# A change to a kernel

A Trainium2 kernel in raw Bass. Each change is traced through the code before it is run; then its result is given, and at the end why.

## The inputs

From the reference program:

~~~python
kernel_name = 'mk_adaln_d1_jaxref_r8_660649'
_drawn_inputs = setup_inputs
def setup_inputs(seed: int=0):
    np.random.seed(seed)
    _w = jnp.asarray
    def _L0_attn_setup():
        import jax, jax.numpy as jnp
        import numpy as np
        B, L, C = (4, 128, 128)
        H = 8
        D = C // H
        MAX_SAMPLES = 32
        HALF_S = MAX_SAMPLES // 2
        S = 2 * HALF_S + 1
        K = 64
        MAX_FREQ = 16.0
        MIN_FREQ = 1.0
        def _silu(v):
            return v * jax.nn.sigmoid(v)
        key = jax.random.key(seed)
        ks = jax.random.split(key, 6)
        x = jax.random.normal(ks[0], (B, L, C), dtype=jnp.float32)
        wave_w = jax.random.normal(ks[1], (2 * H, C), dtype=jnp.float32) * 0.02
        wave_b = jnp.zeros((2 * H,), dtype=jnp.float32)
        kernel_w = jax.random.normal(ks[2], (H * K, C), dtype=jnp.float32) * (0.1 / np.sqrt(C))
        kernel_b = jnp.zeros((H * K,), dtype=jnp.float32)
        out_w = jax.random.normal(ks[3], (C, C), dtype=jnp.float32) * (0.1 / np.sqrt(C))
        return {'x': x, 'wave_w': wave_w, 'wave_b': wave_b, 'kernel_w': kernel_w, 'kernel_b': kernel_b, 'out_w': out_w}
    _L0_attn_in = _L0_attn_setup()
    def _L0_ffn_setup():
        import jax, jax.numpy as jnp
        import numpy as np
        TOP_K = 2
        key = jax.random.key(seed)
        ks = jax.random.split(key, 5)
        B, S, H, E = (2, 128, 128, 8)
        return {'hidden_states': jax.random.normal(ks[0], (B, S, H), dtype=jnp.float32), 'router_w': jax.random.normal(ks[1], (E, H), dtype=jnp.float32) * 0.02, 'router_b': jax.random.normal(ks[2], (E,), dtype=jnp.float32) * 0.02, 'expert_w': jax.random.normal(ks[3], (E, H, H), dtype=jnp.float32) * 0.02, 'expert_b': jax.random.normal(ks[4], (E, H), dtype=jnp.float32) * 0.02}
    _L0_ffn_in = _L0_ffn_setup()
    _L0_c = _w((lambda *s: np.random.randn(*s).astype(np.float32) * 0.05)(16, 128))
    _L0_wmod = _w((lambda *s: np.random.randn(*s).astype(np.float32) * 0.05)(128, 6 * 128) * 128 ** (-0.5))
    _d = {'L0_attn_x': _L0_attn_in['x'], 'L0_attn_wave_w': _L0_attn_in['wave_w'], 'L0_attn_wave_b': _L0_attn_in['wave_b'], 'L0_attn_kernel_w': _L0_attn_in['kernel_w'], 'L0_attn_kernel_b': _L0_attn_in['kernel_b'], 'L0_attn_out_w': _L0_attn_in['out_w'], 'L0_ffn_router_w': _L0_ffn_in['router_w'], 'L0_ffn_router_b': _L0_ffn_in['router_b'], 'L0_ffn_expert_w': _L0_ffn_in['expert_w'], 'L0_ffn_expert_b': _L0_ffn_in['expert_b'], 'L0_c': _L0_c, 'L0_wmod': _L0_wmod}
    _x0 = _d['L0_attn_x']
    _d['L0_attn_x'] = jax.random.normal(jax.random.fold_in(jax.random.key(seed), 1), (16, 256, 128), dtype=_x0.dtype)
    del _x0
    return _d
def setup_inputs(seed=0):
    import zlib
    import numpy as np
    out = dict(_drawn_inputs(seed))
    spreads = {'L0_attn_wave_b': (0.0, 0.8), 'L0_attn_kernel_b': (0.0, 0.8)}
    factors = {'L0_attn_wave_w': 8.0,
     'L0_attn_kernel_w': 8.0,
     'L0_attn_out_w': 8.0,
     'L0_ffn_router_b': 2.758,
     'L0_ffn_expert_b': 8.0}
    for name, (base, spread) in spreads.items():
        noise = np.random.default_rng([zlib.crc32(name.encode()), seed]).standard_normal(out[name].shape)
        drawn = base * np.exp(spread * noise) if base else spread * noise
        out[name] = jnp.asarray(drawn.astype(out[name].dtype))
    for name, factor in factors.items():
        out[name] = (out[name] * factor).astype(out[name].dtype)
    return out
~~~

## The kernel

This version passes the check below. Parts that the changes do not touch are left out, as marked.

~~~python
from contextlib import ExitStack
import numpy as np
import concourse.bass as bass
from concourse import mybir
ALU = mybir.AluOpType
ACT = mybir.ActivationFunctionType
AX = mybir.AxisListType
F32 = mybir.dt.float32
BF16 = mybir.dt.bfloat16
I16 = mybir.dt.int16
P = 128
B, L, C = 16, 256, 128
LT = L // P
H, D = 8, 16
S, HALF = 33, 16
E = 8
EPS = 1e-5
NP = 3
NW = H * S
HG = 3
NG = -(-H // HG)
UNITS = ((0, 1),) + tuple((i, 2) for i in range(1, B - 1, 2)) + ((B - 1, 1),)
NU = len(UNITS)
BT = 2 * LT
BLK = 6
# ... lines 26 to 28 left out
NGRID = 50
WIDE = 64
ROWS = H + 1
RW = ROWS * S
MW = NB * BLK
END, FAR = 19, 10
# ... lines 35 to 37 left out
def constants():
# ... lines 39 to 46 left out
    pad = np.zeros(END - FAR, np.float32)
    ends = np.stack([np.concatenate([-s[:END], s[S - FAR:], pad]), np.concatenate([s[S - END:], -s[:FAR], pad])])
    sign = np.array([[-1.0, 1.0], [1.0, -1.0]], np.float32)
    edge = np.array([[1.0, 2.0 - L], [2.0 - L, 1.0]], np.float32)
    for name, v in (("ends", ends), ("sign", sign), ("edge", edge)):
        c[name] = np.broadcast_to(np.tile(v.reshape(LT, -1), (BT // LT, 1)).reshape(1, -1), (P, v.size * BT // LT)).astype(np.float32)
    c["lcol"] = (np.arange(P)[:, None] + P * (np.arange(BT)[None, :] % LT)).astype(np.float32)
    c["erow"] = np.broadcast_to(np.arange(NP * E, dtype=np.float32) % E, (P, NP * E)).copy()
    c["pmask"] = (np.arange(NP * E)[:, None] // E == np.arange(NP)[None, :]).astype(np.float32)
    bits = np.repeat(np.array([1 << k for k, _, _ in STAGES], np.int16), NGRID)
# ... lines 57 to 63 stand in the diff
    "experts": (NP * E, [("eb", C), ("pmask", NP)]),
}
def build(nc, t):
    ctx = ExitStack()
    with ctx:
# ... lines 69 to 72 left out
        def sem(name):
            return ctx.enter_context(nc.semaphore(name))
        packs, at = {}, {}
# ... lines 76 to 83 left out
        ident, xrow, off, lcol, erow = (at[n] for n in ("ident", "xrow", "off", "lcol", "erow"))
        ends = at["ends"].rearrange("p (a s) -> p a s", s=2 * END)
        sign, edge = (at[n].rearrange("p (a e) -> p a e", e=2) for n in ("sign", "edge"))
        jcol = at["jcol"].rearrange("p (a j) -> p a j", j=NGRID)
        owT, rwT, eb, pmask = (at[n] for n in ("owT", "rwT", "eb", "pmask"))
        weT = at["weT"].rearrange("p (e c) -> p e c", e=E)
        bits = sb("bits", [P, len(STAGES), NGRID], I16)
        proj = sb("proj", [P, RW])
        kbl = sb("kbl", [NP, RW]); kbr = sb("kbr", [NP, RW]); kbs = sb("kbs", [NP, NP, RW], BF16)
        kbt = sb("kbt", [NP, 2, RW], BF16); kbp = sb("kbp", [NP, RW], BF16)
        one = sb("one", [NP, P], BF16)
        rb = sb("rb", [P, E])
        ebr = sb("ebr", [NP * E, C]); ebs = sb("ebs", [NP * E, NP, C], BF16)
        ebt = sb("ebt", [NP * E, 2, C], BF16); ebp = sb("ebp", [NP * E, C], BF16)
# ... lines 98 to 100 left out
        wmod = sb("wmod", [P, 6 * C])
        modT = sb("modT", [P, 6, B])
# ... lines 103 to 128 left out
        h2T = sb("h2T", [P, BT * P]); h2L = sb("h2L", [P, L])
        lg = sb("lg", [P, BT, E]); top = sb("top", [P, BT, E]); topi = sb("topi", [P, BT, E], mybir.dt.uint32)
        hit = sb("hit", [P, BT, 2, NP * E]); mk = sb("mk", [P, BT, NP * E])
        mkT = sb("mkT", [NP * E, BT * P], BF16); mkL = sb("mkL", [NP * E, L], BF16)
        mkb = [sb(f"mkb{i}", [P, E, BT * P], BF16) for i in range(2)]
        hm = [sb(f"hm{i}", [P, E, L]) for i in range(2)]
        moeT = sb("moeT", [P, BT * P])
        scratch = nc.dram_tensor("mask_rows", (2, E, BT * P), BF16, kind="Internal").ap()
        pT = [bank("pT0"), bank("pT1")]
        pR = [bank("pR0"), bank("pR1")]
        pX = bank("pX")
# ... lines 140 to 146 stand in the diff
        d_out = sem("d_out")
        g_zero = sem("g_zero"); v_zero = sem("v_zero")
        v_kbp = sem("v_kbp"); v_ebp = sem("v_ebp"); v_modT = sem("v_modT"); v_gate = sem("v_gate")
        a_silc = sem("a_silc"); t_mod = sem("t_mod")
        v_bs1 = sem("v_bs1"); v_mv1 = sem("v_mv1"); v_sq1 = sem("v_sq1")
        g_ve1 = sem("g_ve1"); g_rs1 = sem("g_rs1"); a_xn1 = sem("a_xn1")
        a_mu2 = sem("a_mu2"); a_sq2 = sem("a_sq2"); g_ve2 = sem("g_ve2"); g_rs2 = sem("g_rs2"); a_xn2 = sem("a_xn2")
        g_nm1 = sem("g_nm1"); g_nm2 = sem("g_nm2")
        t_xT = sem("t_xT"); a_hT = sem("a_hT"); t_hb = sem("t_hb"); a_hs = sem("a_hs")
        t_row = sem("t_row"); a_row = sem("a_row"); a_th = sem("a_th")
        v_sum = sem("v_sum"); v_fp = sem("v_fp"); v_inv = sem("v_inv"); v_lin = sem("v_lin"); a_u = sem("a_u"); a_uR = sem("a_uR")
        v_eI = sem("v_eI"); v_sc = sem("v_sc"); v_sf = sem("v_sf"); v_near = sem("v_near")
        v_mask = sem("v_mask"); v_lps = sem("v_lps"); v_lpe = sem("v_lpe"); v_pe = sem("v_pe"); v_kap = sem("v_kap")
        a_abs = sem("a_abs"); a_c = sem("a_c"); v_prod = sem("v_prod")
        v_net = sem("v_net"); v_mult = sem("v_mult"); v_end = sem("v_end"); v_endw = sem("v_endw")
        t_A = sem("t_A"); a_A = sem("a_A"); t_ao = sem("t_ao"); a_ao = sem("a_ao"); t_y = sem("t_y"); a_y = sem("a_y")
        a_g = sem("a_g"); t_g = sem("t_g"); v_x2 = sem("v_x2")
        t_x2T = sem("t_x2T"); a_h2T = sem("a_h2T"); t_lg = sem("t_lg"); v_lg = sem("v_lg")
        v_top = sem("v_top"); v_topi = sem("v_topi"); v_hit = sem("v_hit"); v_mk = sem("v_mk")
        t_mk = sem("t_mk"); a_mk = sem("a_mk"); t_mb = sem("t_mb"); v_hm = sem("v_hm")
        t_moe = sem("t_moe"); a_moe = sem("a_moe"); t_out = sem("t_out"); v_out = sem("v_out")
        block = ctx.enter_context(nc.Block())
        N_ZERO = 6
        LAST = NU - 1
        LATE = NU - 2
        def spread(ap, shape, axis):
            return ap.unsqueeze(axis).to_broadcast(shape)
        def run(i, lag, stage, *args):
            if 0 <= i + lag < NU:
                stage(i + lag, *args)
        def second(i, lag, stage, *args):
            if 0 <= i + lag < NU and UNITS[i + lag][1] == 2:
                stage(i + lag, *args)
        def before(n):
            return UNITS[n][0] if n < NU else B
        def tiles(n):
            return LT * UNITS[n][1]
# ... lines 184 to 196 left out
        def late_image(n, b):
            return before(n) + b - before(LATE)
        def masked_before(img):
            return img + 3 * max(img - before(LATE), 0)
        def scale_of(k, n, b):
            return modT[:, k, before(n) + b:before(n) + b + 1]
        def start_of(n, bt, rows, s0, s1):
            c0 = SHIFT[bt % LT]
            return T[n % 2][:, bt, rows, c0 + s0:c0 + s1]
        @block.sync
        def _(sp):
# ... lines 208 to 220 stand in the diff
                    return
                w = tiles(n) * P
                sp.wait_ge(a_mk, n + 1)
                if n >= 2:
                    sp.wait_ge(d_mkb[n % 2], 16 * (n // 2))
                sp.dma_start(scratch[n % 2][:, 0:w], mkT[0:E, 0:w]).then_inc(d_mk, 16)
                sp.wait_ge(d_mk, 16 * (n + 1))
                if n >= 2:
                    sp.wait_ge(v_hm, before(n - 1))
                sp.dma_start(mkb[n % 2][:, :, 0:w], spread(scratch[n % 2][:, 0:w], [P, E, w], 0)).then_inc(d_mkb[n % 2], 16)
            def store(n):
                sp.wait_ge(v_out, n + 1)
                sp.dma_start(rows_of("out", n), of_x(n)).then_inc(d_out, 16)
# ... lines 234 to 236 left out
            sp.wait_ge(d_out, 16 * NU)
        @block.gpsimd
        def _(pool):
            nc.gpsimd.memset(mhalf[:, :], -0.5).then_inc(g_zero, 1)
            nc.gpsimd.memset(proj[:, NW + 2 * H:RW], 0.0).then_inc(g_zero, 1)
            nc.gpsimd.memset(kbl[:, NW + 2 * H:RW], 0.0).then_inc(g_zero, 1)
# ... lines 243 to 246 left out
            def rstd(n, sq, ve, done, rs, out, mu, nm, last):
                w = tiles(n)
                nc.gpsimd.tensor_scalar(ve[:, 0:w], sq[:, 0:w], 1.0 / C, EPS, ALU.mult, ALU.add).then_inc(done, 1)
                pool.wait_ge(done, n + 1)
# ... lines 251 to 262 left out
                rstd(n, sq2, ve2, g_ve2, rs2, g_rs2, mu2, nm2, g_nm2)
            for i in range(-2, NU + 2):
                run(i, 2, rstd1)
                run(i, -1, rstd2)
# ... lines 267 to 282 stand in the diff
                act.wait_ge(meant, count)
                for bt in range(w):
                    ins = nc.scalar.activation(junk[:, bt, :], of_x(n)[:, bt, :], ACT.Square, bias=mu[:, bt:bt + 1],
                                               accum_out=sq[:, bt:bt + 1])
                ins.then_inc(done, 1)
            def stats2(n):
# ... lines 289 to 293 left out
            def normal(n, ready, xn, rs, nm, done):
                act.wait_ge(ready, n + 1)
                for bt in range(tiles(n)):
                    ins = nc.scalar.activation(xn[:, bt, :], of_x(n)[:, bt, :], ACT.Identity,
                                               bias=nm[:, bt:bt + 1], scale=rs[:, bt:bt + 1])
                ins.then_inc(done, 1)
# ... lines 300 to 304 left out
            def norm2(n):
                normal(n, g_nm2, xn2, rs2, nm2, a_xn2)
            def front_hT(n):
                if n == 0:
                    act.wait_ge(v_modT, 2)
                act.wait_ge(t_xT, n + 1)
                if n > 0:
                    act.wait_ge(t_row, LT * before(n))
                    act.wait_ge(t_hb, n)
# ... lines 314 to 321 stand in the diff
                        act.wait_ge(g_zero, N_ZERO)
                    act.wait_ge(t_row, g + 1)
                    if n >= 2 and bt == 0:
                        act.wait_ge(v_mult, LT * before(n - 1))
                    nc.scalar.activation(start_of(n, bt, slice(0, ROWS), 0, S),
                                         pR[g % 2][:, 0:RW].rearrange("p (h s) -> p h s", s=S), ACT.Silu).then_inc(a_row, 1)
            def front_hs(n):
                w = tiles(n)
                act.wait_ge(t_hb, n + 1)
                if n >= 2:
                    act.wait_ge(t_ao, before(n - 1))
                dst = hs[n % 2][:, 0:w, :, :].rearrange("p t (j a) (q d) -> p (t j) (a q) d", a=2, q=2)[:, :, 0:4:3, :]
                nc.scalar.activation(dst, pX[:, 0:w * C].rearrange("p (x a d) -> p x a d", a=2, d=D), ACT.Copy).then_inc(a_hs, 1)
            def front_wave(n):
                act.wait_ge(a_row, LT * before(n + 1))
                if n > 0:
                    act.wait_ge(v_sum, n)
                for q in range(LT):
                    own = slice(q, tiles(n), LT)
                    wave = T[n % 2][:, own, H, SHIFT[q]:SHIFT[q] + 2 * H]
                    nc.scalar.activation(th[:, own, 0, :], wave[:, :, 0:H], ACT.Tanh, scale=0.5)
                    ins = nc.scalar.activation(th[:, own, 1, :], wave[:, :, H:2 * H], ACT.Tanh)
                ins.then_inc(a_th, 1)
            def front_u(n):
                if n == 0:
                    act.wait_ge(d_early, 16)
                act.wait_ge(v_lin, n + 1)
                for bt in range(tiles(n)):
                    ins = nc.scalar.activation(u[:, bt, :], xrow, ACT.Identity, bias=nlf[:, bt:bt + 1],
                                               scale=invf[:, bt:bt + 1])
                ins.then_inc(a_u, 1)
                act.wait_ge(a_u, n + 1)
# ... lines 354 to 369 stand in the diff
                if n > 0:
                    act.wait_ge(t_ao, before(n - 1) + min(b, UNITS[n - 1][1] - 1) + 1)
                for m in halves:
                    for j in range(H // 2):
                        k = 4 * m + j
                        act.wait_ge(t_A, 8 * img + k + 1)
                        nc.scalar.activation(A[b][:, m, 2 * j:2 * j + 2, :].rearrange("p h l -> p (h l)"), pT[k % 2][:, :],
                                             ACT.Copy).then_inc(a_A, 1)
            def mid_ao(n):
                w = tiles(n) * P
                act.wait_ge(t_ao, before(n + 1))
# ... lines 381 to 383 left out
            def mid_y(n):
                w = tiles(n) * P
# ... lines 386 to 389 left out
            def mid_gate(n):
                if n == 0:
                    act.wait_ge(v_gate, 3)
                act.wait_ge(a_y, n + 1)
                for b in range(UNITS[n][1]):
                    nc.scalar.activation(y[:, b * L:(b + 1) * L], y[:, b * L:(b + 1) * L], ACT.Copy,
# ... lines 396 to 401 stand in the diff
                for b in range(UNITS[n][1]):
                    nc.scalar.activation(h2T_of(n)[:, b * L:(b + 1) * L], pX[:, b * L:(b + 1) * L], ACT.Identity,
                                         bias=scale_of(3, n, b), scale=scale_of(4, n, b)).then_inc(a_h2T, 1)
            def back_mk(n):
                w = tiles(n) * P
                act.wait_ge(t_mk, n + 1)
                if 0 < n < LAST:
                    act.wait_ge(t_moe, before(n))
                    act.wait_ge(d_mk, 16 * n)
                nc.scalar.activation(mkT_of(n)[:, 0:w], pL[0:NP * E, 0:w], ACT.Copy).then_inc(a_mk, 1)
            def back_moe(n):
                if n > 0:
                    act.wait_ge(t_out, n)
                act.wait_ge(t_moe, before(n + 1))
                for b in range(UNITS[n][1]):
# ... lines 417 to 433 stand in the diff
                run(i, -2, back_moe)
# ... lines 435 to 464 stand in the diff
                dve.wait_ge(done, 2)
# ... lines 466 to 471 stand in the diff
                                               ALU.mult, ALU.add).then_inc(done, 1)
                dve.wait_ge(done, 6)
                nc.vector.scalar_tensor_tensor(out, parts[:, 2, :], of_part[:, 2:3], sums_[:, 1, :],
                                               ALU.mult, ALU.add).then_inc(done, 1)
            def start():
                nc.vector.memset(warm[:, :], 0.0).then_inc(v_zero, 1)
# ... lines 478 to 498 stand in the diff
                nc.vector.tensor_scalar(gaT[:, :, :], gaT[:, :, :], 0.25, None, ALU.max).then_inc(v_gate, 1)
                dve.wait_ge(v_gate, 2)
                nc.vector.scalar_tensor_tensor(gate, gsT[:, :, :], -1.0, gaT[:, :, :], ALU.add, ALU.mult).then_inc(v_gate, 1)
            def stats1(n):
                w = tiles(n)
                dve.wait_ge(d_x[n], 16)
                for bt in range(w):
                    ins = nc.vector.bn_stats(st1[:, bt, :], of_x(n)[:, bt, :])
                ins.then_inc(v_bs1, 1)
                dve.wait_ge(v_bs1, n + 1)
                for bt in range(w):
                    ins = nc.vector.bn_aggr(mv1[:, bt, :], st1[:, bt, :])
                ins.then_inc(v_mv1, 1)
                dve.wait_ge(v_mv1, n + 1)
                if n > 0:
                    dve.wait_ge(g_nm1, n)
                nc.vector.tensor_scalar(mu1[:, 0:w], mv1[:, 0:w, 0], -1.0, None, ALU.mult)
                nc.vector.tensor_scalar(sq1[:, 0:w], mv1[:, 0:w, 1], float(C), None, ALU.mult).then_inc(v_sq1, 1)
            def line(n):
                w = tiles(n)
                dve.wait_ge(a_th, n + 1)
                nc.vector.tensor_reduce(sums[:, 0:w, :], th[:, 0:w, :, :], AX.X, ALU.add).then_inc(v_sum, 1)
                dve.wait_ge(v_sum, n + 1)
                nc.vector.tensor_scalar(f[:, 0:w], sums[:, 0:w, 0], FREQ_T / H, FREQ_MID, ALU.mult, ALU.add)
                nc.vector.scalar_tensor_tensor(lp[:, 0:w], sums[:, 0:w, 1], PHASE / H, lcol[:, 0:w], ALU.mult,
                                               ALU.add).then_inc(v_fp, 1)
                dve.wait_ge(v_fp, n + 1)
                nc.vector.reciprocal(invf[:, 0:w], f[:, 0:w]).then_inc(v_inv, 1)
                dve.wait_ge(v_inv, n + 1)
                nc.vector.scalar_tensor_tensor(nlf[:, 0:w], lp[:, 0:w], -1.0, invf[:, 0:w], ALU.mult, ALU.mult).then_inc(v_lin, 1)
            def ends_of(n):
                w = tiles(n)
                nc.vector.tensor_tensor(lps[:, 0:w, :], spread(lp[:, 0:w], [P, w, 2], 2), sign[:, 0:w, :],
                                        ALU.mult).then_inc(v_lps, 1)
                nc.vector.tensor_tensor(fe[:, 0:w, :], spread(f[:, 0:w], [P, w, 2 * END], 2), ends[:, 0:w, :], ALU.mult)
                dve.wait_ge(v_lps, n + 1)
                nc.vector.tensor_tensor(lpe[:, 0:w, :], lps[:, 0:w, :], edge[:, 0:w, :], ALU.add).then_inc(v_lpe, 1)
                dve.wait_ge(v_lpe, n + 1)
                both = fe[:, 0:w, :].rearrange("p a (e s) -> p a e s", e=2)
                nc.vector.tensor_tensor(both, both,
                                        spread(lpe[:, 0:w, :], [P, w, 2, END], 3), ALU.add).then_inc(v_pe, 1)
                dve.wait_ge(v_pe, n + 1)
                nc.vector.tensor_scalar(kap[:, 0:w, :, :], both, 0.0, 1.0, ALU.max, ALU.min).then_inc(v_kap, 1)
            def grid(n):
# ... lines 543 to 547 left out
                nc.vector.scalar_tensor_tensor(eI[:, 0:w, :], uR[:, 0:w, :], ROUND, jcol[:, 0:w, :], ALU.subtract,
                                               ALU.add).then_inc(v_eI, 1)
                nc.vector.tensor_scalar(sc[:, 0:w, :], uR[:, 0:w, 0:NB], ROUND, -float(HALF), ALU.subtract, ALU.max).then_inc(v_sc, 1)
                dve.wait_ge(v_eI, n + 1)
                nc.vector.tensor_tensor(mask[:, :, 0:w, :], spread(eI[:, 0:w, :], [P, nk, w, NGRID], 1),
                                        spread(bits[:, :, :], [P, nk, w, NGRID], 2), ALU.bitwise_and).then_inc(v_mask, 1)
                dve.wait_ge(v_sc, n + 1)
                nc.vector.scalar_tensor_tensor(sf[:, 0:w, :], sc[:, 0:w, :], float(HALF), u[:, 0:w, 0:NB],
# ... lines 556 to 562 stand in the diff
                for k in stages:
                    bit, j0, j1 = STAGES[k]
                    if k == 0:
                        dve.wait_ge(v_mask, n + 1)
# ... lines 567 to 569 left out
                    w = tiles(n)
                    rows = T[n % 2][:, 0:w, 0:H, :]
# ... lines 572 to 574 left out
            def products(n):
                dve.wait_ge(v_kap, n + 1)
                dve.wait_ge(a_row, LT * before(n + 1))
                for q in range(LT):
                    own = slice(q, tiles(n), LT)
# ... lines 580 to 585 left out
            def sum_ends(n):
# ... lines 587 to 589 left out
                nc.vector.tensor_reduce(endw[:, 0:w, 1, :], prodF[:, 0:w, :, :], AX.X, ALU.add).then_inc(v_endw, 1)
            def spread_out(n, b):
# ... lines 592 to 595 left out
                if n > 0:
                    dve.wait_ge(t_A, 8 * (before(n - 1) + min(b, UNITS[n - 1][1] - 1) + 1))
                for bt in range(2 * b, 2 * b + 2):
                    nc.vector.tensor_tensor(
# ... lines 600 to 602 left out
                        ALU.mult).then_inc(v_mult, 1)
                dve.wait_ge(v_mult, LT * (img + 1))
# ... lines 605 to 609 left out
            def residual(n):
# ... lines 611 to 617 left out
            def route(n):
                w = tiles(n)
                if n == 0:
                    dve.wait_ge(d_late, 32)
                dve.wait_ge(t_lg, n + 1)
                nc.vector.tensor_tensor(lg[:, 0:w, :], pL[:, 0:w * E].rearrange("p (a e) -> p a e", e=E),
                                        spread(rb[:, :], [P, w, E], 1), ALU.add).then_inc(v_lg, 1)
# ... lines 625 to 633 left out
                nc.vector.tensor_tensor(hit[:, 0:w, :, :], spread(spread(erow, [P, 2, NP * E], 1), [P, w, 2, NP * E], 1),
                                        spread(topi[:, 0:w, 0:2], [P, w, 2, NP * E], 3), ALU.is_equal).then_inc(v_hit, 1)
# ... lines 636 to 638 left out
                nc.vector.tensor_tensor(mk[:, 0:w, :], hit[:, 0:w, 0, :], hit[:, 0:w, 1, :], ALU.add).then_inc(v_mk, 1)
            def masked(n, b):
                dve.wait_ge(a_h2T, before(n) + b + 1)
                if n > 0:
                    dve.wait_ge(t_moe, before(n - 1) + min(b, UNITS[n - 1][1] - 1) + 1)
                own = h2T_of(n)[:, b * L:(b + 1) * L]
                if n >= LATE:
                    for k in range(4):
                        dve.wait_ge(t_mb, 4 * late_image(n, b) + k + 1)
                        nc.vector.tensor_tensor(hm[b][:, 2 * k:2 * k + 2, :],
                                                mask_bank(k)[:, :].rearrange("p (e l) -> p e l", e=2),
                                                spread(own, [P, 2, L], 1), ALU.mult).then_inc(v_hm, 1)
                    return
                if b == 0:
                    dve.wait_ge(d_mkb[n % 2], 16 * (n // 2 + 1))
                nc.vector.tensor_tensor(hm[b][:, :, :], mkb[n % 2][:, :, b * L:(b + 1) * L],
                                        spread(own, [P, E, L], 1), ALU.mult).then_inc(v_hm, 1)
            def total(n):
                dve.wait_ge(t_out, n + 1)
                nc.vector.tensor_tensor(of_x(n), moe_bank(n)[:, 0:tiles(n) * C].rearrange("p (a c) -> p a c", c=C),
# ... lines 659 to 677 stand in the diff
                run(i, 0, spread_out, 0)
                run(i, 1, grid)
                run(i, -1, route)
                second(i, 0, spread_out, 1)
# ... lines 682 to 692 stand in the diff
            route(LATE)
            total(LATE - 1)
            masked(LATE, 0)
            route(LAST)
            masked(LATE, 1)
            masked(LAST, 0)
            total(LATE)
            total(LAST)
        @block.tensor
        def _(pe):
            mm = nc.tensor.matmul
            def warm_up(count):
                for _ in range(count):
                    mm(pE[:, :], warm[:, 0:P], warm[:, :], start=True, stop=True)
# ... lines 707 to 717 stand in the diff
                    pe.wait_ge(a_hs, n)
                if n > 2:
                    pe.wait_ge(a_h2T, before(n - 2))
# ... lines 721 to 731 stand in the diff
                        pe.wait_ge(a_row, g - 1)
                    dst = pR[g % 2][:, 0:RW]
                    mm(dst, one[:, :], kbp[:, :], start=True, stop=False)
                    pe.wait_ge(a_hT, before(n) + bt // 2 + 1)
                    if g == 0:
                        pe.wait_ge(d_proj, 48)
                        pe.wait_ge(g_zero, 2)
                    mm(dst, hT[:, bt * P:(bt + 1) * P], proj[:, :], start=False, stop=True).then_inc(t_row, 1)
            def front_hb(n):
                pe.wait_ge(a_hT, before(n + 1))
# ... lines 742 to 744 left out
            def mid_A(n, b, m):
                img = before(n) + b
                if m == 0:
                    pe.wait_ge(v_end, img + 1)
                for j in range(H // 2):
                    k = 4 * m + j
                    if 8 * img + k >= 2:
                        pe.wait_ge(a_A, 8 * img + k - 1)
                    for a in range(2):
                        for i in range(LT):
                            c0 = (2 * a + i) * P
                            ins = nc.tensor.transpose(pT[k % 2][:, c0:c0 + P],
                                                      AT[:, 2 * b + i, 2 * j + a, m * P:(m + 1) * P], ident)
                    ins.then_inc(t_A, 1)
# ... lines 759 to 772 left out
            def mid_y(n):
                w = tiles(n) * P
                if n == 0:
                    pe.wait_ge(d_late, 32)
                pe.wait_ge(a_ao, n + 1)
                mm(pY[:, 0:w], owT, aoT[:, 0:w], start=True, stop=True).then_inc(t_y, 1)
            def mid_gate(n):
                pe.wait_ge(a_g, before(n + 1))
                for bt in range(tiles(n)):
                    ins = nc.tensor.transpose(pY[:, bt * C:(bt + 1) * C], y[:, bt * P:(bt + 1) * P], ident)
                ins.then_inc(t_g, 1)
            def back_x2T(n):
                pe.wait_ge(a_xn2, n + 1)
                pe.wait_ge(a_hs, min(n + 3, NU))
                if n > 0:
                    pe.wait_ge(a_h2T, before(n))
                for bt in range(tiles(n)):
                    ins = nc.tensor.transpose(pX[:, bt * P:(bt + 1) * P], xn2[:, bt, :], ident)
                ins.then_inc(t_x2T, 1)
# ... lines 792 to 797 stand in the diff
                for bt in range(tiles(n)):
                    ins = mm(pL[:, bt * E:(bt + 1) * E], h2T_of(n)[:, bt * P:(bt + 1) * P], rwT, start=True, stop=True)
                ins.then_inc(t_lg, 1)
            def back_mk(n):
                pe.wait_ge(v_mk, n + 1)
                for bt in range(tiles(n)):
                    ins = nc.tensor.transpose(pL[0:NP * E, bt * P:(bt + 1) * P], mk[:, bt, :], ident)
                ins.then_inc(t_mk, 1)
            def back_mb(n, b):
                pe.wait_ge(a_mk, n + 1)
                q = late_image(n, b)
                for k in range(4):
                    if q > 0:
                        pe.wait_ge(v_hm, masked_before(before(n) + b - 1) + k + 1)
# ... lines 812 to 815 left out
            def back_experts(n, b):
                img = before(n) + b
                if n < LATE:
                    pe.wait_ge(v_hm, img + 1)
                if b == 0:
                    pe.wait_ge(a_mk, n + 1)
                    if n == 0:
                        pe.wait_ge(v_ebp, 8)
                    if n == LAST:
                        pe.wait_ge(v_x2, NU)
                    elif n > 0:
                        pe.wait_ge(v_out, n)
                dst = moe_bank(n)[:, b * L:(b + 1) * L]
                mm(dst, ebp[:, :], mkT_of(n)[:, b * L:(b + 1) * L], start=True, stop=False)
                for e in range(E):
                    if n >= LATE and e % 2 == 0:
                        pe.wait_ge(v_hm, masked_before(img) + e // 2 + 1)
                    ins = mm(dst, weT[:, e, :], hm[b][:, e, :], start=False, stop=(e == E - 1))
                ins.then_inc(t_moe, 1)
            def back_out(n):
                pe.wait_ge(a_moe, before(n + 1))
                for bt in range(tiles(n)):
# ... lines 838 to 858 stand in the diff
                run(i, 0, mid_A, 0, 1)
                run(i, -1, back_mk)
                run(i, 0, mid_attend, 0, 0)
                run(i, 0, mid_attend, 0, 1)
            mid_A(LATE, 1, 0)
            mid_A(LATE, 1, 1)
# ... lines 865 to 879 stand in the diff
            back_mk(LATE)
            back_mb(LATE, 0)
            back_x2T(LAST)
            back_logits(LAST)
            back_experts(LATE, 0)
            back_mb(LATE, 1)
            back_mk(LAST)
            back_experts(LATE, 1)
            back_mb(LAST, 0)
# ... lines 889 to 891 left out
def kernel(L0_attn_x, L0_attn_wave_w, L0_attn_wave_b, L0_attn_kernel_w, L0_attn_kernel_b, L0_attn_out_w,
# ... lines 893 to 905 left out
    for r0, r1 in ((0, 0), (32, H)):
# ... lines 907 to 912 left out
    arrays["eb"] = a(np.tile(np.asarray(L0_ffn_expert_b), (NP, 1)))
# ... lines 914 to 929 left out
~~~

## The check

Each version is built for the chip and then run in the instruction-level simulator with its race detector on. The run must end, and the outputs must be finite and agree with the reference within bounds. A version can fail by a data race, a semaphore race, a deadlock, NaN or inf, wrong values, a read of memory that it has not written, or a refusal by the build. The simulator fills memory that was never written with NaN and refuses most reads of bytes that still belong to an earlier tile.

## Change 1, to the kernel above

~~~diff
--- before.py
+++ after.py
@@ -57,7 +57,8 @@
     c["bits"] = np.broadcast_to(bits, (P, len(STAGES) * NGRID)).copy()
     return c
 PACKS = {
-    "early": (P, [("ident", P), ("xrow", NGRID), ("jcol", BT * NGRID), ("off", BLK), ("ends", BT * 2 * END),
+    "first": (P, [("ident", P)]),
+    "early": (P, [("xrow", NGRID), ("jcol", BT * NGRID), ("off", BLK), ("ends", BT * 2 * END),
                   ("sign", BT * 2), ("edge", BT * 2), ("lcol", BT)]),
     "proj": (P, [("kwl", NW), ("wvT", 40)]),
     "late": (P, [("erow", NP * E), ("owT", P), ("rwT", E), ("weT", E * P)]),
@@ -140,7 +141,7 @@
         pY = bank("pY")
         pE = bank("pE")
         pL = bank("pL")
-        d_c = sem("d_c"); d_wmod = sem("d_wmod"); d_early = sem("d_early"); d_late = sem("d_late"); d_kb = sem("d_kb")
+        d_c = sem("d_c"); d_wmod = [sem(f"d_wmod{i}") for i in range(2)]; d_first = sem("d_first"); d_early = sem("d_early"); d_late = sem("d_late"); d_kb = sem("d_kb")
         d_proj = sem("d_proj"); d_bits = sem("d_bits"); d_exp = sem("d_exp")
         d_x = [sem(f"d_x{i}") for i in range(NU)]
         d_mk = sem("d_mk"); d_mkb = [sem(f"d_mkb{i}") for i in range(2)]
@@ -208,13 +209,19 @@
             def load_x(n):
                 sp.dma_start(of_x(n), rows_of("x", n)).then_inc(d_x[n], 16)
             load_x(0)
+            sp.dma_start(packs["first"][:, :], t["first"]).then_inc(d_first, 16)
+            sp.dma_start(proj[:, 0:NW], t["proj"][:, 0:NW]).then_inc(d_proj, 16)
+            sp.dma_start(proj[:, NW:NW + H], t["proj"][:, NW:NW + H]).then_inc(d_proj, 16)
+            sp.dma_start(proj[:, NW + H:NW + 2 * H], t["proj"][:, NW + 32:NW + 40]).then_inc(d_proj, 16)
+            load_x(1)
             sp.dma_start(packs["early"][:, :], t["early"]).then_inc(d_early, 16)
             sp.dma_start(bits[:, :, :], t["bits"].rearrange("p (k j) -> p k j", j=NGRID)).then_inc(d_bits, 16)
-            load_x(1)
             sp.dma_start(packs["experts"][:, :], t["experts"]).then_inc(d_exp, 16)
+            sp.wait_ge(a_hT, 1)
+            load_x(2)
             sp.dma_start(packs["late"][:, :], t["late"]).then_inc(d_late, 16)
             sp.dma_start(rb[:, :], t["rb"].rearrange("(a e) -> a e", a=1).to_broadcast([P, E])).then_inc(d_late, 16)
-            for n in range(2, NU):
+            for n in range(3, NU):
                 load_x(n)
             def masks(n):
                 if n >= LATE:
@@ -267,16 +274,14 @@
         @block.scalar
         def _(act):
             act.dma_start(cT[:, :], t["cT"]).then_inc(d_c, 16)
-            act.dma_start(wmod[:, :], t["wmod"]).then_inc(d_wmod, 16)
+            act.dma_start(wmod[:, 0:2 * C], t["wmod"][:, 0:2 * C]).then_inc(d_wmod[0], 16)
             act.dma_start(kbl[:, 0:NW], t["kbl"].to_broadcast([NP, NW])).then_inc(d_kb, 16)
             wvb = t["wvb"].rearrange("r a -> a r")
             act.dma_start(kbl[:, NW:NW + H], wvb[:, 0:H].to_broadcast([NP, H])).then_inc(d_kb, 16)
             act.dma_start(kbl[:, NW + H:NW + 2 * H], wvb[:, 32:32 + H].to_broadcast([NP, H])).then_inc(d_kb, 16)
             act.wait_ge(d_c, 16)
             nc.scalar.activation(scT[:, :], cT[:, :], ACT.Silu).then_inc(a_silc, 1)
-            act.dma_start(proj[:, 0:NW], t["proj"][:, 0:NW]).then_inc(d_proj, 16)
-            act.dma_start(proj[:, NW:NW + H], t["proj"][:, NW:NW + H]).then_inc(d_proj, 16)
-            act.dma_start(proj[:, NW + H:NW + 2 * H], t["proj"][:, NW + 32:NW + 40]).then_inc(d_proj, 16)
+            act.dma_start(wmod[:, 2 * C:6 * C], t["wmod"][:, 2 * C:6 * C]).then_inc(d_wmod[1], 16)
             def squares(n, junk, total, mu, meant, count, sq, done):
                 w = tiles(n)
                 nc.scalar.activation(mu[:, 0:w], total[:, 0:w], ACT.Copy, scale=-1.0 / C).then_inc(meant, 1)
@@ -314,8 +319,8 @@
                 for b in range(UNITS[n][1]):
                     nc.scalar.activation(hT[:, b * L:(b + 1) * L], pX[:, b * L:(b + 1) * L], ACT.Identity,
                                          bias=scale_of(0, n, b), scale=scale_of(1, n, b)).then_inc(a_hT, 1)
-            def front_row(n, b):
-                for bt in range(LT * b, min(LT * (b + 1), tiles(n))):
+            def front_row(n, *own):
+                for bt in (q for q in own if q < tiles(n)):
                     g = LT * before(n) + bt
                     if g == 0:
                         act.wait_ge(v_zero, 1)
@@ -354,16 +359,18 @@
                 if n > 0:
                     act.wait_ge(v_sc, n)
                 nc.scalar.activation(uR[:, 0:tiles(n), :], u[:, 0:tiles(n), :], ACT.Copy, bias=ROUND).then_inc(a_uR, 1)
-            def front_c(n):
-                w = tiles(n)
-                act.wait_ge(v_near, n + 1)
-                if n > 0:
-                    act.wait_ge(v_mult, LT * before(n))
+            def front_c(n, r0, r1):
+                w = tiles(n)
+                if r0 == 0:
+                    act.wait_ge(v_near, n + 1)
+                    if n > 0:
+                        act.wait_ge(v_mult, LT * before(n))
                 cells = c[:, 0:w, :].rearrange("p a (j r) -> p a j r", r=BLK)
-                for r in range(BLK):
-                    ins = nc.scalar.activation(cells[:, :, :, r], near[:, 0:w, :], ACT.Abs, bias=off[:, r:r + 1])
-                ins.then_inc(a_abs, 1)
-                act.wait_ge(a_abs, n + 1)
+                for r in range(r0, r1):
+                    nc.scalar.activation(cells[:, :, :, r], near[:, 0:w, :], ACT.Abs, bias=off[:, r:r + 1]).then_inc(a_abs, 1)
+            def front_fall(n):
+                w = tiles(n)
+                act.wait_ge(a_abs, BLK * (n + 1))
                 nc.scalar.activation(c[:, 0:w, :], c[:, 0:w, :], ACT.Relu, bias=1.0, scale=-1.0).then_inc(a_c, 1)
             def mid_A(n, b, halves=(0, 1)):
                 img = before(n) + b
@@ -396,6 +403,8 @@
                                          scale=scale_of(2, n, b)).then_inc(a_g, 1)
             def back_h2T(n):
                 act.wait_ge(t_x2T, n + 1)
+                if n == 0:
+                    act.wait_ge(v_modT, 4)
                 if n > 0 and n != LAST:
                     act.wait_ge(v_hm, before(n))
                     act.wait_ge(t_lg, n)
@@ -417,17 +426,23 @@
                     nc.scalar.activation(moeT[:, b * L:(b + 1) * L], moe_bank(n)[:, b * L:(b + 1) * L], ACT.Copy,
                                          scale=scale_of(5, n, b)).then_inc(a_moe, 1)
             for i in range(-2, LAST):
+                second(i, -1, mid_A, 1)
                 run(i, 1, front_hT)
-                second(i, -1, mid_A, 1)
+                run(i, 0, front_c, 0, 1)
                 run(i, -1, mid_ao)
+                run(i, 0, front_c, 1, 2)
+                run(i, 1, front_row, 0)
+                run(i, 0, front_c, 2, 3)
                 run(i, -1, mid_y)
                 run(i, -1, mid_gate)
-                run(i, 1, front_row, 0)
                 run(i, 1, front_row, 1)
+                run(i, 0, front_c, 3, BLK)
+                run(i, 1, front_row, 2)
+                run(i, 0, front_fall)
+                run(i, 1, front_row, 3)
                 run(i, 1, front_wave)
+                run(i, -1, stats2)
                 run(i, 1, front_hs)
-                run(i, 0, front_c)
-                run(i, -1, stats2)
                 run(i, -1, norm2)
                 run(i, 1, front_u)
                 run(i, -1, back_h2T)
@@ -435,30 +450,30 @@
                 run(i, 0, mid_A, 0)
                 run(i, -1, back_mk)
                 run(i, 2, norm1)
-            mid_A(LATE, 1, (0,))
-            front_c(LAST)
-            mid_A(LATE, 1, (1,))
+            mid_A(LATE, 1)
+            front_c(LAST, 0, BLK)
             mid_ao(LATE)
+            front_fall(LAST)
             mid_y(LATE)
             mid_gate(LATE)
             mid_A(LAST, 0)
             stats2(LATE)
             mid_ao(LAST)
-            norm2(LATE)
             mid_y(LAST)
             mid_gate(LAST)
+            norm2(LATE)
             back_h2T(LATE)
             back_moe(LATE - 1)
             stats2(LAST)
+            norm2(LAST)
             back_mk(LATE)
-            norm2(LAST)
             back_h2T(LAST)
             back_mk(LAST)
             back_moe(LATE)
             back_moe(LAST)
         @block.vector
         def _(dve):
-            def parts_on_partitions(x_, rest, parts, sums_, out, of_part, done):
+            def parts_of(x_, rest, parts, done):
                 nc.vector.tensor_copy(parts[:, 0, :], x_).then_inc(done, 1)
                 dve.wait_ge(done, 1)
                 nc.vector.tensor_tensor(rest, x_, parts[:, 0, :], ALU.subtract).then_inc(done, 1)
@@ -466,6 +481,8 @@
                 nc.vector.tensor_copy(parts[:, 1, :], rest).then_inc(done, 1)
                 dve.wait_ge(done, 3)
                 nc.vector.tensor_tensor(parts[:, 2, :], rest, parts[:, 1, :], ALU.subtract).then_inc(done, 1)
+            def on_partitions(parts, sums_, out, of_part, done):
+                dve.wait_ge(done, 4)
                 nc.vector.tensor_scalar(sums_[:, 0, :], parts[:, 0, :], of_part[:, 0:1], None, ALU.mult).then_inc(done, 1)
                 dve.wait_ge(done, 5)
                 nc.vector.scalar_tensor_tensor(sums_[:, 1, :], parts[:, 1, :], of_part[:, 1:2], sums_[:, 0, :],
@@ -478,21 +495,28 @@
                 nc.vector.memset(one[:, :], 1.0).then_inc(v_zero, 1)
                 nc.vector.memset(T[0][:, :, :, :], 0.0).then_inc(v_zero, 1)
             def projection_parts():
-                dve.wait_ge(d_early, 16)
                 dve.wait_ge(d_kb, 48)
                 dve.wait_ge(g_zero, 3)
-                parts_on_partitions(kbl[:, :], kbr[:, :], kbs, kbt, kbp[:, :], ident[0:NP, 0:NP], v_kbp)
+                parts_of(kbl[:, :], kbr[:, :], kbs, v_kbp)
+            def projection_rows():
+                dve.wait_ge(d_first, 16)
+                on_partitions(kbs, kbt, kbp[:, :], ident[0:NP, 0:NP], v_kbp)
             def expert_parts():
                 dve.wait_ge(d_exp, 16)
-                parts_on_partitions(eb, ebr[:, :], ebs, ebt, ebp[:, :], pmask, v_ebp)
+                parts_of(eb, ebr[:, :], ebs, v_ebp)
+                on_partitions(ebs, ebt, ebp[:, :], pmask, v_ebp)
+            def selectors():
                 nc.vector.tensor_copy(sel[:, :, :], spread(ident[0:NP * E, 0:E], [NP * E, E, P], 2)).then_inc(v_ebp, 1)
-            def modulation():
-                dve.wait_ge(t_mod, 1)
-                nc.vector.tensor_copy(modT[:, :, :].rearrange("p k b -> p (k b)"), pR[0][:, 0:6 * B]).then_inc(v_modT, 1)
-                dve.wait_ge(v_modT, 1)
-                nc.vector.tensor_scalar(modT[:, 1:5:3, :], modT[:, 1:5:3, :], 1.0, None, ALU.add).then_inc(v_modT, 1)
+            def modulation(part):
+                ks = slice(0, 2) if part == 0 else slice(2, 6)
+                dve.wait_ge(t_mod, part + 1)
+                nc.vector.tensor_copy(modT[:, ks, :].rearrange("p k b -> p (k b)"),
+                                      pL[:, ks.start * B:ks.stop * B]).then_inc(v_modT, 1)
+                dve.wait_ge(v_modT, 2 * part + 1)
+                nc.vector.tensor_scalar(modT[:, 3 * part + 1, :], modT[:, 3 * part + 1, :], 1.0, None, ALU.add).then_inc(v_modT, 1)
             def gates():
                 gate = modT[:, 2:6:3, :]
+                dve.wait_ge(v_modT, 3)
                 nc.vector.tensor_scalar(gsT[:, :, :], gate, 0.0, 2.0, ALU.is_ge, ALU.mult)
                 nc.vector.scalar_tensor_tensor(gaT[:, :, :], gate, -1.0, gate, ALU.mult, ALU.max).then_inc(v_gate, 1)
                 dve.wait_ge(v_gate, 1)
@@ -556,7 +580,7 @@
                                                ALU.min, ALU.subtract).then_inc(v_sf, 1)
                 dve.wait_ge(v_sf, n + 1)
                 if n > 0:
-                    dve.wait_ge(a_abs, n)
+                    dve.wait_ge(a_abs, BLK * n)
                 nc.vector.tensor_tensor(near[:, 0:w, :], sf[:, 0:w, :], spread(f[:, 0:w], [P, w, NB], 2),
                                         ALU.mult).then_inc(v_near, 1)
             def network(n, stages):
@@ -659,19 +683,21 @@
                                         of_x(n),
                                         ALU.add).then_inc(v_out, 1)
             start()
-            for i in range(-2, LAST):
+            stats1(0)
+            projection_parts()
+            modulation(0)
+            projection_rows()
+            for i in range(-1, LAST):
                 run(i, 0, network, range(0, 2))
                 run(i, 2, stats1)
-                if i == -2:
-                    projection_parts()
-                    modulation()
-                    gates()
+                if i == -1:
+                    expert_parts()
                 run(i, 0, sum_ends)
                 run(i, 0, network, range(2, 4))
                 run(i, -2, masked, 0)
                 run(i, 0, network, range(4, 5))
+                run(i, -1, residual)
                 second(i, -2, masked, 1)
-                run(i, -1, residual)
                 run(i, 0, network, range(5, 6))
                 run(i, 1, line)
                 run(i, 1, ends_of)
@@ -682,11 +708,13 @@
                 run(i, 1, products)
                 run(i, -2, total)
                 if i == 0:
-                    expert_parts()
+                    modulation(1)
+                    gates()
+                    selectors()
             network(LAST, range(0, 6))
             sum_ends(LAST)
+            masked(LATE - 1, 0)
             spread_out(LAST, 0)
-            masked(LATE - 1, 0)
             residual(LATE)
             masked(LATE - 1, 1)
             residual(LAST)
@@ -707,11 +735,13 @@
             pe.wait_ge(v_zero, 1)
             warm_up(9)
             pe.wait_ge(a_silc, 1)
-            pe.wait_ge(d_wmod, 16)
-            for k in range(6):
-                ins = mm(pR[0][:, k * B:(k + 1) * B], wmod[:, k * C:(k + 1) * C], scT[:, :], start=True, stop=True)
-            ins.then_inc(t_mod, 1)
-            pe.wait_ge(d_early, 16)
+            def modulation(part, ks):
+                pe.wait_ge(d_wmod[part], 16)
+                for k in ks:
+                    ins = mm(pL[:, k * B:(k + 1) * B], wmod[:, k * C:(k + 1) * C], scT[:, :], start=True, stop=True)
+                ins.then_inc(t_mod, 1)
+            modulation(0, range(0, 2))
+            pe.wait_ge(d_first, 16)
             def front_xT(n):
                 pe.wait_ge(a_xn1, n + 1)
                 if n > 0:
@@ -721,11 +751,10 @@
                 for bt in range(tiles(n)):
                     ins = nc.tensor.transpose(pX[:, bt * P:(bt + 1) * P], xn1[:, bt, :], ident)
                 ins.then_inc(t_xT, 1)
-            def front_row(n, b):
-                for bt in range(LT * b, min(LT * (b + 1), tiles(n))):
+            def front_row(n, *own):
+                for bt in (q for q in own if q < tiles(n)):
                     g = LT * before(n) + bt
                     if g == 0:
-                        pe.wait_ge(v_modT, 1)
                         pe.wait_ge(v_kbp, 7)
                         pe.wait_ge(v_zero, 2)
                     if g >= 2:
@@ -792,6 +821,7 @@
             def back_logits(n):
                 if n == 0:
                     pe.wait_ge(d_late, 32)
+                    pe.wait_ge(v_modT, 3)
                 pe.wait_ge(a_h2T, before(n + 1))
                 if n > 0:
                     pe.wait_ge(a_mk, n)
@@ -838,21 +868,24 @@
                     ins = nc.tensor.transpose(moe_bank(n)[:, bt * P:(bt + 1) * P], moeT[:, bt * P:(bt + 1) * P], ident)
                 ins.then_inc(t_out, 1)
             for i in range(-2, LAST):
+                second(i, -1, mid_A, 1, 0)
                 run(i, 1, front_xT)
-                second(i, -1, mid_A, 1, 0)
                 second(i, -1, mid_A, 1, 1)
                 second(i, -1, mid_attend, 1, 0)
                 second(i, -1, mid_attend, 1, 1)
+                run(i, 1, front_row, 0)
                 run(i, -1, mid_y)
-                run(i, 1, front_row, 0)
+                run(i, 1, front_row, 1)
                 run(i, -1, mid_gate)
-                run(i, 1, front_row, 1)
+                run(i, 1, front_row, 2, 3)
+                if i == -1:
+                    modulation(1, range(2, 6))
                 run(i, 1, front_hb)
                 if i == -1:
                     warm_up(9)
                 run(i, -2, back_experts, 0)
+                second(i, -2, back_experts, 1)
                 run(i, -1, back_x2T)
-                second(i, -2, back_experts, 1)
                 run(i, -1, back_logits)
                 run(i, 0, mid_A, 0, 0)
                 run(i, -2, back_out)
@@ -865,15 +898,15 @@
             mid_attend(LATE, 1, 0)
             mid_attend(LATE, 1, 1)
             mid_y(LATE)
+            back_experts(LATE - 1, 0)
             mid_gate(LATE)
             mid_A(LAST, 0, 0)
             mid_A(LAST, 0, 1)
             mid_attend(LAST, 0, 0)
             mid_attend(LAST, 0, 1)
-            back_experts(LATE - 1, 0)
             mid_y(LAST)
+            back_experts(LATE - 1, 1)
             back_x2T(LATE)
-            back_experts(LATE - 1, 1)
             mid_gate(LAST)
             back_logits(LATE)
             back_out(LATE - 1)
~~~

### Trace

1. Hunks in order.
 - PACKS: `ident` moves into a new pack "first"; "early" keeps xrow, jcol, off, ends, sign, edge, lcol.
 - Semaphores: `d_wmod` becomes two, `d_first` is new.
 - sync: loads "first", proj (three DMAs), x1, then early, bits, experts; `a_hT` gate before `load_x(2)`.
 - scalar: wmod split at column 2*C; proj loads removed.
 - `front_row(n, *own)`; `front_c` split by r, with `front_fall`; `a_abs` counts BLK per unit; `back_h2T` waits `v_modT` 4.
 - ACT loop and tail reordered.
 - vector: `parts_on_partitions` split; `d_early` wait replaced by `d_first`; `modulation(part)` reads pL; `gates`, `selectors`; `near` waits BLK*n; loop starts at -1.
 - tensor: modulation in two parts into pL; `d_early` wait becomes `d_first`; `v_modT` wait dropped from `front_row`, added to `back_logits`; reorders.

2. Does `ident` arrive before its readers? PE waits `d_first` 16 before `front_xT`. DVE waits it in `projection_rows`, before `ident[0:NP, 0:NP]` and before `selectors`. Both are ordered.

3. Who now waits for the "early" bytes? Readers printed: ACT `front_u` (xrow), ACT `front_c` (off), DVE `line` (lcol), DVE `ends_of` (sign, ends, edge), DVE `grid` (jcol). Before the change DVE began `projection_parts` with `dve.wait_ge(d_early, 16)`, which covered all its later reads. That line is gone, and its replacement is on `d_first`, which covers ident only.
 DVE's trip i=-1 runs stats1(1), expert_parts, line(0), ends_of(0). `line(0)` waits `a_th` 1 and `v_sum` 1, then reads `lcol[:, 0:w]`. No `d_early` wait lies in it.

4. Does `a_th` 1 imply that early has landed? `front_wave(0)` on ACT waits `a_row` 2. `front_row(0, ..)` on ACT waits v_zero, g_zero, t_row. PE's `front_row` waits v_kbp 7, v_zero 2, a_hT, d_proj 48, g_zero 2. None of these follows `d_early`: d_proj and d_first belong to other DMAs. PE's former `d_early` wait, which also fed this chain, was removed. ACT's own wait, `act.wait_ge(d_early, 16)` in `front_u(0)`, stands after `front_wave(0)` on ACT and is itself behind `v_lin`, which `line(0)` raises. So it cannot protect `line(0)`. It does protect ACT's `off`, since front_c(0) follows at i=0, and jcol in `grid`, through uR.

5. Can `d_exp` stand in? DVE waits `d_exp` 16 in `expert_parts` at i=-1, and experts is issued after early on the same queue. The Trainium skill, on DMA, says completion is not FIFO per issuing engine: a later DMA using fewer engines says nothing about an earlier one on the others. "early" covers 128 partitions, so up to 16 engines; "experts" has NP * E = 24 partitions, whose largest divisor up to 16 is 12. Four engines remain uncovered, so this gives no order. `d_x[1]` is for a DMA issued before early and proves nothing. The read of lcol, and those of sign and ends in `ends_of(0)`, are unordered with the DMA write.

6. Parts left out: a few ACT and Pool lines (norm1, the rstd body) are unseen. The DVE path from `start()` to `line(0)` is fully printed.

7. pL reuse: PE part 0 writes pL columns 0..31, and part 1 columns 32..95, at i=-1 after `front_row(0)`. That waits a_hT, behind ACT's `v_modT` 2, so the DVE copy of part 0 has finished. `back_logits(0)` waits `v_modT` 3, after the copy of part 1. No bank conflict here.

8. modT: part 0 writes k=0,1 then k=1 plus one (v_modT 1, 2); part 1 writes k=2..5 then k=4 plus one (3, 4). `gates` waits 3 and touches k=2,5, disjoint from k=4. ACT waits v_modT 2, then 4, and v_gate 3 before using k=2. Counts agree.

9. v_kbp and v_ebp: parts give 1..4, on_partitions waits 4 and raises 5, 6, 7, and selectors raises v_ebp to 8. PE asks for 7 and 8. Met.

10. a_abs: six increments per unit; front_fall(0) waits 6, front_fall(1) 12, and near(1) waits 6. LAST issues front_c(LAST, 0, BLK), also six. The v_near and v_mult waits sit at r0 == 0, on every first part.

11. Cycles? sync's `a_hT` 1 needs x0, first, wmod half 0 and cT, all issued earlier or on ACT. Middle trip: PE issues rows 0, mid_y, row 1, mid_gate, rows 2 and 3; ACT evacuates row 0 before mid_y and row 1 after mid_gate, so PE's row 2 wait on `a_row` g-1 (row 0) is met. Tail: DVE masked(LATE-1, 1) follows residual(LATE), whose t_g comes from PE mid_gate(LATE), issued before back_experts(LATE-1, 1). `mid_y(LAST)` is behind mid_ao(LAST), still after stats2(LATE). No cycle appears.

12. Weighing: one fault is found, DVE's first read of lcol against the early DMA, with no printed semaphore path. It is the earliest such read and does not depend on later stages. In time the DMA probably lands well before `a_th`, so values may be sound and NaN is less likely than a race report. The remaining doubt is whether the detector treats the same-queue `d_exp` as ordering. The forecast is a data race on the early pack in `line(0)`, followed by `ends_of(0)`.

Verdict before the run: it fails with a data race (chance of passing: 13 in 100).

### Result

The version failed with a data race.

~~~text
RaceCondition: Single-core race (core 0)
READ(early) without proper synchronization with prior op WRITE(early) that updates d_early to 16, but this READ only waited on d_early >= 0. The prior op is SDMA packets on HWDGE queue of SP (qSPDynamicHW) engines 0,1,2,3,4,5,6,7,8,9,10,11,12,13,14,15 (#6 on engine 0).
Prior Instruction I-58 :  SP DMACopy out=[dt.float32@early_set:[[428, 128], [1, 428]]] in=[dt.float32@in_early_set:[[428, 128], [1, 428]]] queue=qSPDynamicHW mode=Copy oob_is_err=True cce_op=AluOpType.bypass single_packet=False ant_dge_precooked=True  update:S[d_early]+=16
Current Instruction I-1315 : DVE TensorScalarPtr out=[dt.float32@lp_set:[[4, 128], [1, 2]]] in=[dt.float32@sums_set+1:[[8, 128], [2, 2]], 2, dt.float32@early_set+424:[[428, 128], [1, 2]]] op0=AluOpType.mult reverse0=False op1=AluOpType.add reverse1=False apply_transpose=False is_tensor_scalar_addr=False is_scalar_tensor_tensor=True is_tensor_tensor_scan=False negate_second_output=False  update:S[v_fp]++1
Prior Instruction Traceback:
  File
~~~

## Trying a fix

Steps 3 to 5 found this fault: I-1315 is `line(0)`'s write of `lp`, reading `early` at +424, which is `lcol`, against I-58's `d_early` increment of 16. The Vector engine needs its own `d_early` wait, placed before `line(0)`, which also covers `ends_of(0)` and `grid(0)`.

~~~diff
--- before.py
+++ after.py
@@ -541,4 +541,6 @@
             def line(n):
                 w = tiles(n)
+                if n == 0:
+                    dve.wait_ge(d_early, 16)
                 dve.wait_ge(a_th, n + 1)
                 nc.vector.tensor_reduce(sums[:, 0:w, :], th[:, 0:w, :, :], AX.X, ALU.add).then_inc(v_sum, 1)
~~~

The wait stands before the first Vector read of the pack, and `ends_of(0)` and `grid(0)` follow it on that engine. It adds no cycle, because sync issues `early` before its own `a_hT` gate. `d_early` receives one increment of 16, so the count is met. The remaining risk is a second race hidden by the first in the reordered loops or left-out lines; the printed counts hold, so passing is likely. Chance of passing: 85 in 100.

The patched version passed the check.

The run confirms that the `d_early` wait cures the fault; the patched version was not run on a chip. The cause's "needs its own `d_early` wait" is too strong: an ACT wait before the `a_th` increment in `front_wave(0)` would order `line(0)` too. The patch also holds back the first `tensor_reduce`, which reads nothing of the pack; a wait just before the `lp` instruction would spare it.

## Why change 1 failed

The rule comes from the Trainium skill's DMA page: data has landed only after the full completion count, and a later DMA on the same queue that uses fewer engines says nothing about the others. Before the change, the wait in `projection_parts` covered all later reads of the pack on DVE. A chip could read unloaded bytes if the DMA is late; likely it lands first (not run).

The trace in hindsight. Steps 3 to 5 decided it, and step 3 names the removed wait.

One false detail is in step 4: ACT's wait "is itself behind `v_lin`". In `front_u` the line `act.wait_ge(d_early, 16)` precedes `act.wait_ge(v_lin, n + 1)`. It still cannot help, because it follows `front_wave(0)`, which raises `a_th`.

Step 11's "needs x0, first, wmod half 0 and cT" is short: DVE's `projection_parts` also waits `d_kb` 48 and `g_zero` 3 before `modulation(0)`.

Step 11's link from `residual` to `t_g` and step 4's claim for `jcol` "through uR" rest on left-out lines; in the patched version `jcol` no longer depends on that path. The result settles step 12's doubt: the checker did not take the `d_exp` wait as ordering.

To carry over. When a DMA pack is split and a wait is retargeted to the new part's semaphore, list every reader of the bytes left behind on each engine. Check that each still follows a full wait on the old semaphore.
